# A change to a kernel

A Trainium2 kernel in raw Bass. Each change is traced through the code before it is run; then its result is given, and at the end why.

## The inputs

From the reference program:

~~~python
kernel_name = 'mk_adaln_attn_ffn_d1_seqx_r8_0d0b8c'
~~~

The reference program's inputs, by name, type and shape:

~~~text
x: float32 [64, 32, 512]
itok_B_0_15: int32 [64]
condB_codebook: float32 [64]
L0_cond_weights: float32 [16, 32, 32]
L0_attn_Wq: float32 [512, 4096]
L0_attn_bq: float32 [4096]
L0_attn_Wk: float32 [512, 4096]
L0_attn_bk: float32 [4096]
L0_attn_Wv: float32 [512, 4096]
L0_attn_bv: float32 [4096]
L0_attn_Wo: float32 [4096, 512]
L0_attn_bo: float32 [512]
L0_attn_gq: float32 [4096]
L0_attn_gk: float32 [4096]
L0_cond2_weight: float32 [512, 512]
L0_cond2_scale_log: float32 [512, 4, 1]
L0_cond2_lora_A: float32 [64, 512]
L0_cond2_lora_B: float32 [512, 64]
L0_ffn_A: float32 [8, 16, 512]
L0_ffn_B: float32 [8, 512, 16]
L0_ffn_Wr: float32 [8, 512]
L0_ffn_br: float32 [8]
~~~

## The kernel

This version passes the check below. Parts that the changes do not touch are left out, as marked.

~~~python
from contextlib import ExitStack
import concourse.bass as bass
from concourse import mybir
F32 = mybir.dt.float32
F32R = mybir.dt.float32r
I32 = mybir.dt.int32
ALU = mybir.AluOpType
ACT = mybir.ActivationFunctionType
AX = mybir.AxisListType.X
P = 128
B, C, D = 64, 32, 512
KI = D // P
TOK = B * C
HALF = TOK // 2
NT = TOK // P
NB = P // C
NCH = 4
TC = NT // NCH
CH = TC * P
H = 32
# ... lines 21 to 26 stand in the diff
G = 4
RANK = 64
LORA_SCALE = 32.0 / RANK
NCODE = 64
E_ = 8
R_ = 16
LR = E_ * R_ + E_
# ... lines 34 to 53 left out
def levels_v(s):
# ... lines 55 to 61 stand in the diff
    v_spill = nc.dram_tensor("v_spill", (NP, NT, P, 2 * DH), F32, kind="Internal").ap()
    with ExitStack() as ctx:
        def sb(name, shape, dt=F32):
            return ctx.enter_context(nc.sbuf_tensor(name, shape, dt))
        def sem(name):
            return ctx.enter_context(nc.semaphore(name))
# ... lines 68 to 78 left out
        sl = sb("sl", [P, KI * G])
        ek = sb("ek", [P, KI * G])
        er = sb("er", [P, KI * G])
        ep = sb("ep", [P, KI * G])
# ... lines 83 to 90 stand in the diff
        mx = sb("mx", [P, C])
        rsum = sb("rsum", [P, C])
        rinv = sb("rinv", [P, C])
        wraw = sb("wraw", [P, 2048])
        accr = sb("accr", [P, 4096])
        with ExitStack() as mem_a:
            snap = mem_a.enter_context(nc.sbuf_tensor("snap", [P, 4, 512], F32))
            qreg = mem_a.enter_context(nc.sbuf_tensor("qreg", [P, 4096], F32))
            sqst = mem_a.enter_context(nc.sbuf_tensor("sqst", [P, 5, 512], F32))
            xs_hi = mem_a.enter_context(nc.sbuf_tensor("xs_hi", [P, 7, 2, HALF], F32R))
            xs_lo = mem_a.enter_context(nc.sbuf_tensor("xs_lo", [P, 7, 2, HALF], F32R))
            with ExitStack() as mem_qk:
                wa = mem_qk.enter_context(nc.sbuf_tensor("wa", [P, 4096], F32R))
# ... lines 104 to 107 left out
        with ExitStack() as mem_b:
# ... lines 109 to 115 left out
            low_t_lo = mem_b.enter_context(nc.sbuf_tensor("low_t_lo", [P, CH], F32R))
            wo_main = mem_b.enter_context(nc.sbuf_tensor("wo_main", [P, 14, 2, 1024], F32R))
# ... lines 118 to 127 stand in the diff
        tt = ({j: sqst[:, j, :] for j in (1, 2, 3, 4)},
              {j: qreg[:, 1536 + j * 512:2048 + j * 512] for j in (1, 2, 3, 4)})
        blk = {(name, par): qk[:, (2 * i + par) * 512:(2 * i + par + 1) * 512]
               for i, name in enumerate(("q_lo", "q_hi", "k_lo", "k_hi")) for par in range(2)}
# ... lines 132 to 135 left out
        qv = (qreg[:, 0:1024], accr[:, 0:1024])
# ... lines 137 to 144 stand in the diff
        v_out = {11: vo[:, 0, :], 22: vo[:, 1, :], 21: sqst[:, 0, :], 12: sqst[:, 1, :]}
# ... lines 146 to 170 left out
        bank = [ctx.enter_context(nc.psum_tensor(f"bank{i}", [P, 512], F32)) for i in range(8)]
# ... lines 172 to 179 left out
        def pv_bank(b, r):
            return bank[4 + 2 * (b % 2) + r]
        def pv_part(b, r, h):
            return pv_bank(b, r)[:, h * 256:(h + 1) * 256].rearrange("p (t n) -> p t n", t=TC)
# ... lines 184 to 193 stand in the diff
        ld_code = sem("ld_code")
        ld_quant = [sem("ld_quant0"), sem("ld_quant1")]
# ... lines 196 to 203 left out
        iota_done = sem("iota_done")
        warm_ready = sem("warm_ready")
# ... lines 206 to 211 stand in the diff
        chain = sem("chain")
        mixed = sem("mixed")
        x_act = sem("x_act")
        x_dve = sem("x_dve")
        t_hi = sem("t_hi")
        t_lo = sem("t_lo")
# ... lines 218 to 235 left out
        v_hi = {j: sem(f"v{j}_hi") for j in range(1, 8)}
# ... lines 237 to 242 stand in the diff
        stat_done = sem("stat_done")
# ... lines 244 to 295 left out
        def _(sp):
            def load_x(c):
                sp.dma_start(x_in[c], x_nat[:, c * TC:(c + 1) * TC, :]).then_inc(ld_x[c], 16)
            sp.dma_start(cw, cond_w).then_inc(ld_cond, 16)
# ... lines 300 to 306 left out
            def load_raw(h):
                sp.wait_ge(w_lo[1], h)
                sp.wait_ge(w_lo[4], h)
                sp.wait_ge(s_added[3], h)
# ... lines 311 to 321 stand in the diff
                    sp.wait_ge(w_lo[4], H)
# ... lines 323 to 371 left out
            for s in range(N_QK, N_ST):
# ... lines 373 to 393 left out
                store_v(s, 22, c22_done)
# ... lines 395 to 402 stand in the diff
                    load_v(2)
# ... lines 404 to 461 left out
        def _(pe):
            def warm_up(count):
# ... lines 464 to 492 stand in the diff
            def product(s, j, dst, first):
                k = 0
                if s < N_QK:
                    h, n = s // 2, s % 2
                    for kt in range(2):
                        for lo, xpart in ((0, xs_hi), (0, xs_lo), (1, xs_hi)):
# ... lines 499 to 501 left out
                            ins = pe.matmul(dst[:, :], wa[:, col:col + P], xpart[:, j - 1, kt, n * CH:(n + 1) * CH],
# ... lines 503 to 516 left out
                ins.then_inc(p_done[j], 1)
# ... lines 518 to 531 left out
                    weights_ready(s, j)
# ... lines 533 to 540 stand in the diff
                    pe.wait_ge(c21_done, s - 1)
                product(s, 1, bank_a(s), True)
# ... lines 543 to 581 stand in the diff
                dst = bank[3 + 4 * (h % 2)]
# ... lines 583 to 590 left out
                for n in range(NCH):
                    s, part = 2 * h + n % 2, ("lo", "hi")[n // 2]
                    q, k = blk["q_" + part, s % (3 if part == "lo" else 2)], blk["k_" + part, s % 2]
                    for t in range(TC):
                        for j in range(NB):
                            cols = slice(t * P + j * C, t * P + (j + 1) * C)
                            at = (n * TC + t) * C
                            ins = pe.matmul(dst[j * C:(j + 1) * C, at:at + C], q[:, cols], k[:, cols],
                                            start=True, stop=True)
                ins.then_inc(scored, 1)
            def norm_sums():
                pe.wait_ge(acc_done, N_SQ - SQ_DIRECT)
                pe.wait_ge(kept, H)
                for t in range(NT):
                    for j in range(NB):
                        cols = slice(t * P + j * C, t * P + (j + 1) * C)
                        pe.matmul(bank[3][j * C:(j + 1) * C, t:t + 1], acc[:, 0, cols], ones[:, 0:1], start=True, stop=True)
                for j in range(NB):
                    keys = acc[:, 1, :].rearrange("p (t n) -> p t n", t=NT)[:, :, j * C:(j + 1) * C]
# ... lines 610 to 632 stand in the diff
                    scores(s // 2 - 1)
# ... lines 634 to 639 stand in the diff
                p3(s)
            def pv(b):
# ... lines 642 to 660 left out
                for h in range(2):
                    for t in range(TC):
                        for d in range(2):
                            for r in range(2):
                                rows = slice(r * 64, (r + 1) * 64)
                                out = pv_bank(b, r)[d * 64:(d + 1) * 64, (h * TC + t) * 64:(h * TC + t + 1) * 64]
                                ins = pe.matmul(out, values(b)[rows, t, h * DH + d * 64:h * DH + (d + 1) * 64],
                                                pt[rows, b % 2, h, t, r * 64:(r + 1) * 64], start=True, stop=True)
                ins.then_inc(pv_done, 1)
# ... lines 670 to 672 left out
            for s in range(N_QK, N_ST):
# ... lines 674 to 678 left out
                if s == N_QK + 1:
# ... lines 680 to 685 stand in the diff
                p7(s)
# ... lines 687 to 815 left out
        def _(act):
# ... lines 817 to 822 left out
            def split_qk(g, h):
                col, n, src = {1: (0, 512, 0), 6: (1024, 512, 1024), 7: (2048, 256, 1536), 3: (2560, 256, 1792),
                               4: (3072 + 512 * (h % 2), 256, 768)}[g]
                if g in (1, 4):
                    act.wait_ge(ld_raw, 16 * (h + 1))
                else:
                    act.wait_ge(s_added[{6: 2, 7: 3, 3: 4}[g]], h + 1)
                if g == 4:
                    if h >= 2:
                        act.wait_ge(p_done[4], 2 * h - 2)
                elif h >= 1:
                    act.wait_ge(p_done[{1: 2, 6: 5, 7: 7, 3: 3}[g]], 2 * h)
                act.activation(wa[:, col:col + n], wraw[:, src:src + n], ACT.Copy).then_inc(w_hi[g], 1)
            def split_v(j, q):
# ... lines 837 to 855 left out
                    act.wait_ge(scored, H)
# ... lines 857 to 885 stand in the diff
                    act.wait_ge(c11_done, s)
                if s < N_QK:
                    act.activation(a1, bank_a(s)[:, :], ACT.Identity, bias=vec[:, s // 2, 0:1], scale=1.0).then_inc(a1_kept, 1)
                else:
                    act.activation(a1, bank_a(s)[:, :], ACT.Copy).then_inc(a1_kept, 1)
            def keep_a2(s):
# ... lines 892 to 896 left out
                else:
                    act.activation(a2[s % 2], bank_a(s)[:, :], ACT.Copy).then_inc(a2_kept, 1)
            def keep_a3(s):
# ... lines 900 to 904 left out
                else:
                    act.activation(a3, bank_a(s)[:, :], ACT.Copy).then_inc(a3_kept, 1)
            def square(count, kind, n, src, bias):
                if count <= SQ_DIRECT:
                    dst = acc_of(kind, n)
                else:
                    if count > SQ_DIRECT + 3:
                        act.wait_ge(acc_done, count - SQ_DIRECT - 3)
                    dst = sq_slot(count)
                if bias is None:
                    act.activation(dst, src, ACT.Square).then_inc(sq_ready, 1)
                else:
                    act.activation(dst, src, ACT.Square, bias=bias, scale=1.0).then_inc(sq_ready, 1)
            def gain(name, s, ready):
                q = blk[name, s % (3 if name == "q_lo" else 2)]
                act.activation(q, q, ACT.Copy, scale=vec[:, s // 2, 3:4]).then_inc(ready, 1)
# ... lines 921 to 943 stand in the diff
# ... lines 944 to 950 left out
                if s % 2 == 1 and h + 1 < H:
                    split_qk(6, h + 1)
                elif s % 2 == 0 and s >= 2:
# ... lines 954 to 959 stand in the diff
                    split_v(5, 0)
# ... lines 961 to 966 stand in the diff
                if s % 2 == 0 and s >= 2 and h + 1 < H:
                    split_qk(1, h + 1)
# ... lines 969 to 1092 left out
            def last_keep(half):
                act.wait_ge(logit_kept, half + 1)
                src = last_raw(half)[:, 0:2 * LR].rearrange("p (t n) -> p t n", t=2)
                act.activation(rl[:, 2 * half:2 * half + 2, 0:E_ * R_], src[:, :, 0:E_ * R_], ACT.Copy).then_inc(rl_kept, 1)
            def last_exp(half):
                act.wait_ge(logit_shift, NCH + half)
                part = lex[:, 2 * half:2 * half + 2, :]
                act.activation(part, part, ACT.Exp).then_inc(logit_exp, 1)
# ... lines 1101 to 1111 left out
            last_lowt_hi(1)
# ... lines 1113 to 1119 stand in the diff
            pool.wait_ge(const_done, 2)
            pool.affine_select(out=ident[:, :], in_=ident[:, :], compare_op=ALU.not_equal, fill=1.0,
                               base=0, pattern=[[-1, P]], channel_multiplier=1).then_inc(const_done, 1)
            def add_qk(k, h):
# ... lines 1124 to 1130 left out
                if k == 2:
                    pool.wait_ge(s_added[1], h + 1)
                    pool.tensor_tensor(s2, s1, a11, ALU.subtract).then_inc(s_added[2], 1)
                if k == 3:
                    if h >= 1:
                        pool.wait_ge(w_lo[7], h)
                    pool.tensor_tensor(s3, a11, a21, ALU.subtract).then_inc(s_added[3], 1)
                if k == 4:
# ... lines 1139 to 1141 left out
                    pool.tensor_tensor(s4, a12, s2, ALU.subtract).then_inc(s_added[4], 1)
            def add_v(q, parts=(1, 2)):
                a11, a12, a21, a22 = (wraw[:, i * 512:(i + 1) * 512] for i in range(4))
                s2, s1, s3, s4 = (s_v[:, i * 512:(i + 1) * 512] for i in range(4))
                if 1 in parts:
# ... lines 1147 to 1155 left out
                    pool.tensor_tensor(s2, s1, a11, ALU.subtract).then_inc(sv_added[2], 1)
                if 2 in parts:
                    pool.tensor_tensor(s3, a11, a21, ALU.subtract).then_inc(sv_added[3], 1)
                    pool.wait_ge(sv_added[2], q + 1)
# ... lines 1160 to 1172 stand in the diff
                pool.wait_ge(sq_ready, count)
                if count > SQ_DIRECT + 8:
# ... lines 1175 to 1182 stand in the diff
                if s == N_QK - 1:
# ... lines 1184 to 1199 left out
            def low_v(j, q):
                pool.wait_ge(v_hi[j], q + 1)
                pool.tensor_tensor(wv[:, WV_LO[j]:WV_LO[j] + 512], v_raw[j], wv[:, WV[j]:WV[j] + 512].bitcast(F32),
                                   ALU.subtract).then_inc(v_lo[j], 1)
# ... lines 1204 to 1229 left out
            for b in range(2, STEPS, 2):
# ... lines 1231 to 1238 left out
                if b == 16:
                    pool.wait_ge(b_hi, 1)
                    pool.tensor_tensor(b_part[1], b_sb, b_part[0].bitcast(F32), ALU.subtract).then_inc(b_lo, 1)
        @block.vector
        def _(dve):
            chained = [0]
            def link(ins):
                chained[0] += 1
                ins.then_inc(chain, 1)
                dve.wait_ge(chain, chained[0])
            dve.wait_ge(iota_done, 1)
# ... lines 1250 to 1256 stand in the diff
                dve.wait_ge(w_hi[g], h + 1)
                dve.tensor_tensor(wa[:, col + n:col + 2 * n], wraw[:, src:src + n], wa[:, col:col + n].bitcast(F32),
                                  ALU.subtract).then_inc(w_lo[g], 1)
            def low_v(j):
# ... lines 1261 to 1265 left out
                dve.tensor_tensor(wv[:, WV_LO[j]:WV_LO[j] + 512], v_raw[j], wv[:, WV[j]:WV[j] + 512].bitcast(F32),
                                  ALU.subtract).then_inc(v_lo[j], 1)
            def code_steps():
                dve.wait_ge(ld_code, 32)
                link(dve.tensor_reduce(cbmax[:, 0:1], cb[:, :], AX, ALU.max, apply_absolute_value=True))
                link(dve.tensor_scalar(cbmax[:, 0:1], cbmax[:, 0:1], 1e-8, None, ALU.max))
                link(dve.reciprocal(cbmax[:, 1:2], cbmax[:, 0:1]))
                link(dve.tensor_scalar(cb[:, :], cb[:, :], cbmax[:, 1:2], None, ALU.mult))
                link(dve.tensor_tensor(step[:, 0:NCODE - 1], cb[:, 1:NCODE], cb[:, 0:NCODE - 1], ALU.subtract))
                link(dve.tensor_tensor(thr_t[:, 0:NCODE - 1], cb[:, 1:NCODE], cb[:, 0:NCODE - 1], ALU.add))
                link(dve.memset(thr[:, 0:1], -BIG))
                link(dve.memset(thr[:, NCODE:NCODE + 1], BIG))
                link(dve.tensor_scalar(thr[:, 1:NCODE], thr_t[:, 0:NCODE - 1], 0.5, None, ALU.mult))
# ... lines 1279 to 1284 left out
            def code_scales(part):
# ... lines 1286 to 1298 left out
                link(dve.scalar_tensor_tensor(out=er[:, :], in0=ek[:, :], scalar=-LN2_LO, in1=er[:, :], op0=ALU.mult, op1=ALU.add))
                link(dve.tensor_scalar(ep[:, :], er[:, :], TAYLOR[0], None, ALU.mult))
                for coef in TAYLOR[1:4]:
# ... lines 1302 to 1334 stand in the diff
                dve.wait_ge(lora_done, ob + 1)
                dve.tensor_scalar(kept, bank[7 if ob % 2 else 3][:, :], LORA_SCALE, None, ALU.mult).then_inc(lora_used, 1)
# ... lines 1337 to 1353 left out
            def keep_scores(h):
                dve.wait_ge(scored, h + 1)
                if h == 0:
                    dve.wait_ge(t_lo, 16)
                else:
                    dve.wait_ge(spilled, 16 * h)
                dve.tensor_copy(stage, bank[3 + 4 * (h % 2)][:, :]).then_inc(kept, 1)
            def block_11(s):
                dve.wait_ge(p_done[2], s + 1)
                dve.wait_ge(a1_kept, s + 1)
# ... lines 1364 to 1370 stand in the diff
                        dve.wait_ge(scored, H)
                    else:
                        dve.wait_ge(v_stored[11], 16 * (s - N_QK))
                dve.tensor_tensor(dst, bank_c(s)[:, :], a1, ALU.add).then_inc(c11_done, 1)
            def block_22(s):
                dve.wait_ge(p_done[5], s + 1)
                dve.wait_ge(a3_kept, s + 1)
                if s < N_QK:
                    dst = blk["k_hi", s % 2]
                    if s % 2 == 0:
                        dve.wait_ge(scored, s // 2)
                else:
                    dst = v_out[22]
                    if s > N_QK:
                        dve.wait_ge(v_stored[22], 16 * (s - N_QK))
                dve.tensor_tensor(dst, bank_b(s)[:, :], a3, ALU.add).then_inc(c22_done, 1)
            def block_12(s):
                dve.wait_ge(p_done[3], s + 1)
                dve.wait_ge(a2_kept, s + 1)
                if s < N_QK:
                    dst = blk["q_hi", s % 2]
                else:
                    dst = v_out[12]
                    if s == N_QK:
                        dve.wait_ge(acc_done, N_SQ - SQ_DIRECT)
# ... lines 1396 to 1423 stand in the diff
                if s == 59:
# ... lines 1425 to 1503 left out
            def transpose_p(b):
# ... lines 1505 to 1510 left out
                for j in range(NB):
                    rows = slice(j * C, (j + 1) * C)
                    src = sc[q % 2][rows, (b % 4) * 256:(b % 4 + 1) * 256].rearrange("p (h t k) -> p h t k", h=2, t=TC)
                    ins = dve.transpose(pt[rows, b % 2, :, :, j * C:(j + 1) * C], src)
                ins.then_inc(pt_ready, 1)
            def out_lo(b, r):
                dve.wait_ge(o_hi, 2 * b + r + 1)
                for h in range(2):
                    ins = dve.scalar_tensor_tensor(out=ot_part(ot[:, b % 2, 1, h, :], r), in0=pv_part(b, r, h),
# ... lines 1520 to 1522 left out
                ins.then_inc(o_lo, 1)
            taken = 0
            for s in range(N_QK, N_ST):
                u = s - N_QK
                block_22(s)
                if s + 1 < N_ST:
# ... lines 1529 to 1534 stand in the diff
                if u == 29:
# ... lines 1536 to 1675 left out
def kernel(**inputs):
# ... lines 1677 to 1681 left out
    cols = lambda v: v.reshape(-1, P).T
    slices = lambda w: w.reshape(KI, P, -1).transpose(1, 0, 2)
    wq, wk = (a[f"L0_attn_W{n}"].reshape(KI, P, H, DH).transpose(2, 1, 0, 3) for n in "qk")
    wv = a["L0_attn_Wv"].reshape(KI, P, QUADS, 2, 2 * DH).transpose(2, 1, 3, 0, 4).reshape(QUADS, P, -1)
    wo = a["L0_attn_Wo"].reshape(NP, 2, DH, D).transpose(0, 2, 1, 3).reshape(NP, P, -1)
# ... lines 1687 to 1694 stand in the diff
        "wo": wo,
        "vecs": np.stack([cols(a[f"L0_attn_{n}"]) for n in ("bq", "bk", "bv", "gq", "gk")], axis=2),
        "bo": cols(a["L0_attn_bo"]),
# ... lines 1698 to 1716 left out
~~~

## The check

Each version is built for the chip and then run in the instruction-level simulator with its race detector on. The run must end, and the outputs must be finite and agree with the reference within bounds. A version can fail by a data race, a semaphore race, a deadlock, NaN or inf, wrong values, a read of memory that it has not written, or a refusal by the build. The simulator fills memory that was never written with NaN and refuses most reads of bytes that still belong to an earlier tile. The race detector takes semaphore waits and drains, with what follows from them, as order. Queue order serves between TensorE's matmuls and transposes, except in the row-tile case below; on another engine it does not order a compute instruction's write after an earlier compute instruction's read, whatever the distance. It also counts as data races, when nothing orders them, two engines on one PSUM bank and 32-partition quadrant, reads included; two matmuls from different row tiles of one tiling mode into one bank and quadrant; and two Pool instructions in which different Q7 cores both read or both write the same 16 partitions, the cores being counted from each operand's start partition. A wait on an engine's compute instruction covers its earlier compute instructions. Most reads of SBUF or PSUM bytes last written under another tensor's name are refused, padding included.

## Change 1, to the kernel above

~~~diff
--- before.py
+++ after.py
@@ -21,6 +21,7 @@
 DH = 128
 INNER = H * DH
 S16 = 16
+NG8 = P // S16
 NP = H // 2
 EPS = 1e-6
 SCORE_SCALE = 1.0 / DH ** 0.5
@@ -55,7 +56,7 @@
     u = s - N_QK
     if u < 5 or u >= 28:
         return {3: 1, 4: 2, 28: 1}.get(u, 0)
-    return 3 if u in (23, 27) else (3, 2, 3, 2)[u % 4]
+    return 3 if u in (19, 23) else (3, 2, 3, 2)[u % 4]
 def build(nc, x_nat, x_tr, cond_w, cond_idx, codebook, wqk, wv_in, wo_in, vecs, bo, w2, scale_log,
           lora_a, lora_bt, awr, bmat, br, out_t):
     spill = nc.dram_tensor("score_spill", (H, P, NT * C), F32, kind="Internal").ap()
@@ -83,8 +84,8 @@
         e2i = sb("e2i", [P, KI * G], I32)
         gscale = sb("gscale", [P, KI * G])
         grec = sb("grec", [P, KI * G])
-        idx_i = sb("idx_i", [S16, B], I32)
-        row_i = sb("row_i", [S16, 1], I32)
+        idx_i = sb("idx_i", [P, B], I32)
+        row_i = sb("row_i", [P, NG8], I32)
         qv1n = sb("qv1n", [P, NT])
         qn = sb("qn", [P, NT])
         qn2 = sb("qn2", [P, NT])
@@ -118,10 +119,10 @@
             ot = mem_b.enter_context(nc.sbuf_tensor("ot", [P, 2, 2, 2, CH], F32R))
             wo_tail = mem_b.enter_context(nc.sbuf_tensor("wo_tail", [P, 2, 2, 1024], F32R))
         mixw = qreg[:, 0:2048].rearrange("p (t n) -> p t n", t=NT)
-        cw = qreg[0:S16, 2048:3072]
-        idx_f = qreg[0:S16, 3072:3136]
-        onehot = qreg[0:S16, 3136:3200]
-        row_f = qreg[0:S16, 3200:3201]
+        cw = qreg[:, 2048:2176]
+        pick = qreg[:, 2176:2688].rearrange("p (n b) -> p n b", n=NG8)
+        idx_f = qreg[:, 2688:2752]
+        row_f = qreg[:, 2752:2760]
         x_in = {c: t[:, k * 2048:(k + 1) * 2048].rearrange("p (t f) -> p t f", t=TC)
                 for c, t, k in ((0, qk, 0), (2, qk, 1), (1, accr, 0), (3, accr, 1))}
         b12 = (sqst[:, 0, :], snap[:, 2, :], sqst[:, 0, :], qk[:, 3584:4096])
@@ -137,8 +138,9 @@
         update = (qreg[:, 1024:2048], accr[:, 2048:3072])
         qf = (qreg[:, 2048:3072], accr[:, 1024:2048])
         qm = qreg[:, 3072:4096]
-        la = (qreg[0:RANK, 3072:3584], accr[0:RANK, 3072:3584])
-        lbt = (qreg[0:RANK, 3584:4096], accr[0:RANK, 3584:4096])
+        la = (qreg[:, 3072:3584], accr[:, 3072:3584])
+        lbt = (qreg[:, 3584:4096], accr[:, 3584:4096])
+        lora_pad = (qreg[RANK:P, 3072:4096], accr[RANK:P, 3072:4096])
         s_v = qreg[:, 0:2048]
         v_raw = {j: t[:, k * 512:(k + 1) * 512] for j, t, k in
                  ((1, wraw, 0), (2, wraw, 1), (4, wraw, 3), (6, s_v, 0), (5, s_v, 1), (7, s_v, 2), (3, s_v, 3))}
@@ -184,10 +186,25 @@
         def ot_part(o, r):
             return o.rearrange("p (t r n) -> p r t n", t=TC, r=2)[:, r]
         def mix_bank(g, r):
-            return bank[4 * (g == 1) + r]
-        def mix_block(q, j):
-            src = bank[0][q * C:(q + 1) * C, :].rearrange("p (m t j) -> p j t m", m=C // NB, j=NB)[:, j]
-            return mixw[j * C:(j + 1) * C, :, j * C + q:(j + 1) * C:NB], src
+            return bank[4 * (g == 1) + (2, 0, 1, 3)[r]]
+        def mix_block(j, t0, t1):
+            src = bank[0][j * C:(j + 1) * C, :].rearrange("p (n t) -> p t n", t=NT)[:, t0:t1]
+            return mixw[j * C:(j + 1) * C, t0:t1, j * C:(j + 1) * C], src
+        def mixed_at(g, r):
+            return (1 + g if r in (0, 3) else 3 + g) if g < 2 else (2 * g + 1 if r in (0, 3) else 2 * g + 2)
+        X_ACT = ((0, 0), (1, 0), (0, 3), (1, 3), (0, 1), (1, 1), (0, 2), (1, 2),
+                 (2, 0), (2, 3), (2, 1), (2, 2), (3, 0), (3, 3), (3, 1), (3, 2))
+        X_DVE = ((0, "l1"), (1, "l1"), (0, "l2"), (1, "l2"), (0, "t1"), (1, "t1"), (0, "t2"), (0, "t3"), (0, "t4"), (0, "l3"),
+                 (1, "t2"), (1, "t3"), (1, "t4"), (1, "l3"), (2, "l1"), (2, "l2"), (2, "t1"), (2, "t2"), (2, "t3"), (2, "l3"),
+                 (2, "t4"), (3, "l1"), (3, "l2"), (3, "t1"), (3, "t2"), (3, "t3"), (3, "l3"), (3, "t4"))
+        T_LO = ((0, 5), (1, 5), (0, 6), (1, 6), (0, 7), (1, 7), (0, 4), (1, 4),
+                (2, 5), (2, 6), (3, 5), (3, 6), (2, 7), (3, 7), (2, 4), (3, 4))
+        def x_act_at(g, r):
+            return X_ACT.index((g, r)) + 1
+        def x_dve_at(g, what):
+            return X_DVE.index((g, what)) + 1
+        def t_at(g, slot):
+            return T_LO.index((g, slot)) + 1
         ld_cond = sem("ld_cond")
         ld_x = [sem(f"ld_x{c}") for c in range(NCH)]
         ld_vec = sem("ld_vec")
@@ -206,6 +223,7 @@
         const_done = sem("const_done")
         mix_zero = sem("mix_zero")
         mix_raw = sem("mix_raw")
+        mix_first = sem("mix_first")
         mix_done = sem("mix_done")
         onehot_done = sem("onehot_done")
         vec_ready = sem("vec_ready")
@@ -237,6 +255,7 @@
         v_lo = {j: sem(f"v{j}_lo") for j in range(1, 8)}
         sv_added = {g: sem(f"sv{g}_added") for g in (1, 2, 3, 4)}
         v_stored = {c: sem(f"v_stored{c}") for c in (11, 12, 21, 22)}
+        lora_zero = sem("lora_zero")
         lora_done = sem("lora_done")
         lora_used = sem("lora_used")
         w_eff_done = sem("w_eff_done")
@@ -311,11 +330,11 @@
                 sp.wait_ge(s_added[4], h)
                 sp.dma_start(wraw[:, 0:1024], wqk[h]).then_inc(ld_raw, 16)
             load_raw(1)
-            sp.wait_ge(mixed, 4 * KI)
+            sp.wait_ge(mixed, 2 * KI)
             sp.wait_ge(t_lo, 16)
             sp.dma_start(qv[0], w2[:, 0:1024]).then_inc(ld_quant[0], 16)
-            sp.dma_start(la[0], lora_a).then_inc(ld_quant[0], 16)
-            sp.dma_start(lbt[0], lora_bt).then_inc(ld_quant[0], 16)
+            sp.dma_start(la[0][0:RANK], lora_a).then_inc(ld_quant[0], 16)
+            sp.dma_start(lbt[0][0:RANK], lora_bt).then_inc(ld_quant[0], 16)
             def load_v_raw(g, half):
                 if g == 0 and half == 0:
                     sp.wait_ge(w_lo[1], H)
@@ -395,8 +414,8 @@
                 if u == 1:
                     sp.wait_ge(stat_done, 1)
                     sp.dma_start(qv[1], w2[:, 1024:2048]).then_inc(ld_quant[1], 16)
-                    sp.dma_start(la[1], lora_a).then_inc(ld_quant[1], 16)
-                    sp.dma_start(lbt[1], lora_bt).then_inc(ld_quant[1], 16)
+                    sp.dma_start(la[1][0:RANK], lora_a).then_inc(ld_quant[1], 16)
+                    sp.dma_start(lbt[1][0:RANK], lora_bt).then_inc(ld_quant[1], 16)
                 if s + 1 < N_ST:
                     store_v(s + 1, 11, c11_done)
                 else:
@@ -464,29 +483,47 @@
                 for _ in range(count):
                     pe.matmul(bank[7][:, 0:P], rqk[:, 0:P], rqk[:, 0:P], start=True, stop=True)
             pe.wait_ge(warm_ready, 1)
-            warm_up(6)
+            warm_up(7)
             pe.wait_ge(ld_cond, 32)
             pe.wait_ge(onehot_done, 1)
-            for m in range(C // NB):
-                for q in range(NB):
-                    ins = pe.matmul(bank[0][q * C:(q + 1) * C, m * B:(m + 1) * B], cw[:, (NB * m + q) * C:(NB * m + q + 1) * C],
-                                    onehot, start=True, stop=True)
+            for n in range(C // NG8):
+                for j in range(NB):
+                    ins = pe.matmul(bank[0][j * C:(j + 1) * C, n * P:(n + 1) * P].rearrange("p (n t) -> p n t", t=NT),
+                                    cw[:, n * C:(n + 1) * C], pick[:, :, j * NT:(j + 1) * NT], start=True, stop=True)
             ins.then_inc(mix_raw, 1)
             for i in range(8):
-                q = i % NB
-                pe.matmul(bank[7][q * C:(q + 1) * C, 0:B], cw[:, i * C:(i + 1) * C], onehot, start=True, stop=True)
-            warm_up(7)
-            def mix(g):
-                n, kt = g // 2, g % 2
-                for r, (c, i) in enumerate(((n, kt), (n + 2, kt), (n + 2, kt + 2), (n, kt + 2))):
-                    pe.wait_ge(ld_x[c], 16)
-                    if g >= 2:
-                        pe.wait_ge(x_act, 4 if g == 2 else 12)
-                        pe.wait_ge(x_dve, 7 if g == 2 else 21)
-                    for t in range(TC):
-                        ins = pe.matmul(mix_bank(g, r)[:, t * P:(t + 1) * P], x_in[c][:, t, i * P:(i + 1) * P],
-                                        mixw[:, c * TC + t, :], start=True, stop=True)
-                    ins.then_inc(mixed, 1)
+                j = i % NB
+                pe.matmul(bank[7][j * C:(j + 1) * C, 0:NT], cw[:, 0:C], pick[:, 0, 0:NT], start=True, stop=True)
+            warm_up(2)
+            def mix_tile(g, r, c, i, half):
+                rows = slice(half * 64, (half + 1) * 64)
+                for t in range(TC):
+                    yield (mix_bank(g, r)[:, t * P + half * 64:t * P + (half + 1) * 64], x_in[c][rows, t, i * P:(i + 1) * P],
+                           mixw[rows, c * TC + t, rows])
+            def mix_pass(upper, lower):
+                for a, b in zip(mix_tile(*upper, 0), mix_tile(*lower, 1)):
+                    pe.matmul(*a, start=True, stop=True)
+                    ins = pe.matmul(*b, start=True, stop=True)
+                return ins
+            def mix_chunk(c):
+                part = [(i % 2, (0, 3)[i // 2] if c == 0 else (1, 2)[i // 2], c, i) for i in range(KI)]
+                pe.wait_ge(ld_x[c], 16)
+                pe.wait_ge(mix_first if c == 0 else mix_done, NB)
+                for i in range(KI):
+                    ins = mix_pass(part[i], part[(i + 2) % KI])
+                    if i >= 2:
+                        ins.then_inc(mixed, 1)
+            def mix_group(g):
+                kt = g % 2
+                b11, b12_, b22, b21 = ((g, r, c, i) for r, (c, i) in enumerate(((1, kt), (3, kt), (3, kt + 2), (1, kt + 2))))
+                pe.wait_ge(ld_x[1], 16)
+                pe.wait_ge(ld_x[3], 16)
+                pe.wait_ge(x_act, x_act_at(0 if g == 2 else 2, 2))
+                pe.wait_ge(x_dve, x_dve_at(0, "l3") if g == 2 else x_dve_at(2, "t4"))
+                mix_pass(b11, b21)
+                mix_pass(b12_, b22)
+                mix_pass(b21, b11).then_inc(mixed, 1)
+                mix_pass(b22, b12_).then_inc(mixed, 1)
             def lora(ob):
                 pe.matmul(bank[7 if ob % 2 else 3][:, :], lbt[ob // 2][:, ob * P:(ob + 1) * P], la[ob // 2],
                           start=True, stop=True).then_inc(lora_done, 1)
@@ -533,8 +570,8 @@
             def p1(s):
                 weights(s, 1)
                 if s < 2:
-                    pe.wait_ge(x_act, 8 * s + 5)
-                    pe.wait_ge(x_dve, 14 * s + 9)
+                    pe.wait_ge(x_act, x_act_at(2 * s + 1, 1))
+                    pe.wait_ge(x_dve, x_dve_at(2 * s + 1, "l1"))
                 elif s <= N_QK + 1:
                     pe.wait_ge(sq_ready, sq_k_lo(s - 2))
                 else:
@@ -543,39 +580,43 @@
             def p2(s):
                 weights(s, 2)
                 if s < 2:
-                    pe.wait_ge(x_act, 8 * s + 8)
-                    pe.wait_ge(x_dve, 14 * s + 13)
+                    pe.wait_ge(x_act, x_act_at(2 * s + 1, 3))
+                    pe.wait_ge(x_dve, x_dve_at(2 * s + 1, "t1"))
                 if s >= 2:
                     pe.wait_ge(c11_done, s - 1)
                 product(s, 2, bank_c(s), True)
             def p6(s):
                 weights(s, 6)
                 if s < 2:
-                    pe.wait_ge(t_lo, 8 * s + 7)
+                    pe.wait_ge(t_lo, t_at(2 * s + 1, 6))
                 pe.wait_ge(a1_kept, s + 1)
                 product(s, 6, bank_a(s), False)
             def p5(s):
                 weights(s, 5)
                 if s < 2:
                     pe.wait_ge(w_lo[6], 1)
-                    pe.wait_ge(t_lo, 8 * s + 5)
+                    pe.wait_ge(t_lo, t_at(2 * s + 1, 5))
+                    pe.wait_ge(x_dve, x_dve_at(2 * s + 1, "l3"))
                 if s >= 2:
                     pe.wait_ge(c12_done, s - 1)
                 product(s, 5, bank_b(s), True)
             def p7(s):
                 weights(s, 7)
                 if s < 2:
-                    pe.wait_ge(t_lo, 8 * s + 6)
+                    pe.wait_ge(t_lo, t_at(2 * s + 1, 7))
                 pe.wait_ge(a2_kept, s + 1)
                 product(s, 7, bank_a(s), False)
             def p4(s):
                 weights(s, 4)
                 if s < 2:
-                    pe.wait_ge(t_lo, 8 * s + 8)
+                    pe.wait_ge(t_lo, t_at(2 * s + 1, 4))
                 pe.wait_ge(a3_kept, s + 1)
                 product(s, 4, bank_a(s), False)
             def p3(s):
                 weights(s, 3)
+                if s < 2:
+                    pe.wait_ge(x_act, x_act_at(2 * s + 1, 2))
+                    pe.wait_ge(x_dve, x_dve_at(2 * s + 1, "l3"))
                 pe.wait_ge(c22_done, s + 1)
                 product(s, 3, bank_b(s), False)
             def scores(h):
@@ -610,23 +651,28 @@
                     ins = pe.matmul(bank[7][j * C:(j + 1) * C, :].rearrange("p (t k) -> p t k", t=NT), ones[:, 0:C], keys,
                                     start=True, stop=True)
                 ins.then_inc(stat_done, 1)
-            pe.wait_ge(mix_done, NB * NB)
-            mix(0)
-            mix(1)
-            mix(2)
+            mix_chunk(0)
+            mix_chunk(2)
             p1(0)
             p2(0)
+            mix_group(2)
             for s in range(N_QK):
-                p6(s)
-                p5(s)
                 if s == 0:
+                    p5(s)
+                    p6(s)
                     p7(s)
-                    mix(3)
+                    mix_group(3)
                     p4(s)
                     p3(s)
                     p1(s + 1)
                     p2(s + 1)
                     continue
+                if s == 1:
+                    p5(s)
+                    p6(s)
+                else:
+                    p6(s)
+                    p5(s)
                 p1(s + 1)
                 p7(s)
                 if s % 2 == 0:
@@ -634,6 +680,7 @@
                 p2(s + 1)
                 if s in (3, 4):
                     pe.wait_ge(ld_quant[0], 48)
+                    pe.wait_ge(lora_zero, 1)
                     pe.wait_ge(kept, s - 2)
                     lora(s - 3)
                 p4(s)
@@ -680,6 +727,7 @@
                     norm_sums()
                 if s == N_QK + 2:
                     pe.wait_ge(ld_quant[1], 48)
+                    pe.wait_ge(lora_zero, 2)
                     pe.wait_ge(var_ready, 2)
                     lora(2)
                     lora(3)
@@ -857,29 +905,22 @@
                 act.activation(wv[:, WV[j]:WV[j] + 512], v_raw[j], ACT.Copy).then_inc(v_hi[j], 1)
             act.wait_ge(mix_zero, 1)
             act.wait_ge(mix_raw, 1)
-            for q in (2, 3):
-                for j in range(NB):
-                    dst, src = mix_block(q, j)
-                    act.activation(dst, src, ACT.Copy).then_inc(mix_done, 1)
-            def x_blocks(g):
-                n, kt = g // 2, g % 2
-                cols = slice(n * CH, (n + 1) * CH)
-                act.wait_ge(mixed, 4 * g + 1)
-                act.activation(xs_hi[:, 0, kt, cols], mix_bank(g, 0)[:, :], ACT.Copy).then_inc(x_act, 1)
-                act.wait_ge(mixed, 4 * g + 2)
-                if g >= 2:
-                    act.wait_ge(x_dve, 7 * (g - 2) + 4)
-                act.activation(b12[g], mix_bank(g, 1)[:, :], ACT.Copy).then_inc(x_act, 1)
-                act.wait_ge(mixed, 4 * g + 3)
-                act.activation(xs_hi[:, 2, kt, cols], mix_bank(g, 2)[:, :], ACT.Copy).then_inc(x_act, 1)
-                act.wait_ge(mixed, 4 * g + 4)
-                act.activation(xs_hi[:, 1, kt, cols], mix_bank(g, 3)[:, :], ACT.Copy).then_inc(x_act, 1)
-            def x_differences(g):
-                n, kt = g // 2, g % 2
-                cols = slice(n * CH, (n + 1) * CH)
-                for j, slot, made in ((1, 5, 2), (3, 7, 4), (2, 6, 5), (4, 4, 7)):
-                    act.wait_ge(x_dve, 7 * g + made)
-                    act.activation(xs_hi[:, slot - 1, kt, cols], tt[g % 2][j], ACT.Copy).then_inc(t_hi, 1)
+            for t0, t1, ready in ((0, TC, mix_first), (TC, NT, mix_done)):
+                for j in (2, 3):
+                    dst, src = mix_block(j, t0, t1)
+                    act.activation(dst, src, ACT.Copy).then_inc(ready, 1)
+            def x_block(g, r):
+                kt, cols = g % 2, slice(g // 2 * CH, (g // 2 + 1) * CH)
+                act.wait_ge(mixed, mixed_at(g, r))
+                if r == 1 and g == 2:
+                    act.wait_ge(x_dve, x_dve_at(0, "t3"))
+                dst = b12[g] if r == 1 else xs_hi[:, {0: 0, 2: 2, 3: 1}[r], kt, cols]
+                act.activation(dst, mix_bank(g, r)[:, :], ACT.Copy).then_inc(x_act, 1)
+            def difference(g, slot):
+                kt, cols = g % 2, slice(g // 2 * CH, (g // 2 + 1) * CH)
+                j = {5: 1, 6: 2, 7: 3, 4: 4}[slot]
+                act.wait_ge(x_dve, x_dve_at(g, f"t{j}"))
+                act.activation(xs_hi[:, slot - 1, kt, cols], tt[g % 2][j], ACT.Copy).then_inc(t_hi, 1)
             def keep_a1(s):
                 act.wait_ge(p_done[1], s + 1)
                 if s >= 1:
@@ -921,23 +962,43 @@
             def last_q(s):
                 act.wait_ge(c12_done, s + 1)
                 square(sq_q_hi(s), 0, s % 2 + 2, blk["q_hi", s % 2], None)
+            x_block(0, 0)
+            x_block(1, 0)
+            x_block(0, 3)
+            x_block(1, 3)
+            x_block(0, 1)
+            split_qk(1, 0)
+            x_block(1, 1)
+            x_block(0, 2)
+            difference(0, 5)
+            difference(1, 5)
+            x_block(1, 2)
+            split_qk(6, 0)
+            difference(0, 6)
             act.wait_ge(ld_vec, 16)
-            x_blocks(0)
-            split_qk(1, 0)
-            x_differences(0)
-            x_blocks(1)
-            split_qk(6, 0)
+            keep_a1(0)
+            difference(1, 6)
             split_qk(7, 0)
-            x_differences(1)
-            keep_a1(0)
-            x_blocks(2)
+            difference(0, 7)
+            difference(1, 7)
+            x_block(2, 0)
+            x_block(2, 3)
+            x_block(2, 1)
+            x_block(2, 2)
+            split_qk(4, 0)
             keep_a2(0)
-            split_qk(4, 0)
+            difference(0, 4)
+            difference(1, 4)
             split_qk(3, 0)
-            x_differences(2)
+            difference(2, 5)
             keep_a3(0)
-            x_blocks(3)
-            x_differences(3)
+            difference(2, 6)
+            x_block(3, 0)
+            x_block(3, 3)
+            x_block(3, 1)
+            x_block(3, 2)
+            difference(3, 5)
+            difference(3, 6)
             act.wait_ge(vec_ready, 1)
             for s in range(N_QK):
                 if s >= 1:
@@ -954,6 +1015,9 @@
                     split_qk(3, h)
                 if s >= 1:
                     keep_a3(s)
+                else:
+                    difference(2, 7)
+                    difference(3, 7)
                 if s % 2 == 1 and h + 1 < H:
                     split_qk(7, h + 1)
                 if s == N_QK - 1:
@@ -961,6 +1025,8 @@
                     split_v(6, 0)
                 keep_a1(s + 1)
                 if s == 0:
+                    difference(2, 4)
+                    difference(3, 4)
                     split_qk(1, 1)
                 act.wait_ge(c22_done, s + 1)
                 square(sq_k_hi(s), 1, s % 2 + 2, blk["k_hi", s % 2], None)
@@ -1113,7 +1179,7 @@
         @block.gpsimd
         def _(pool):
             pool.memset(rqk[:, 0:P], 1.0).then_inc(warm_ready, 1)
-            pool.iota(row_i[:, :], pattern=[[0, 1]], base=0, channel_multiplier=1).then_inc(iota_done, 1)
+            pool.iota(row_i[:, :], pattern=[[-1, NG8]], base=0, channel_multiplier=1).then_inc(iota_done, 1)
             pool.memset(ones[:, :], 1.0).then_inc(const_done, 1)
             pool.memset(mixw, 0.0).then_inc(mix_zero, 1)
             pool.memset(ident[:, :], 0.0).then_inc(const_done, 1)
@@ -1160,13 +1226,11 @@
                     pool.tensor_tensor(s4, a12, s2, ALU.subtract).then_inc(sv_added[4], 1)
             for k in (1, 2, 3, 4):
                 add_qk(k, 0)
-            def t_low(g):
-                n, kt = g // 2, g % 2
-                cols = slice(n * CH, (n + 1) * CH)
-                for i, (j, slot) in enumerate(((1, 5), (3, 7), (2, 6), (4, 4))):
-                    pool.wait_ge(t_hi, 4 * g + i + 1)
-                    pool.tensor_tensor(xs_lo[:, slot - 1, kt, cols], tt[g % 2][j], xs_hi[:, slot - 1, kt, cols].bitcast(F32),
-                                       ALU.subtract).then_inc(t_lo, 1)
+            def t_low(g, slot):
+                kt, cols = g % 2, slice(g // 2 * CH, (g // 2 + 1) * CH)
+                pool.wait_ge(t_hi, t_at(g, slot))
+                pool.tensor_tensor(xs_lo[:, slot - 1, kt, cols], tt[g % 2][{5: 1, 6: 2, 7: 3, 4: 4}[slot]],
+                                   xs_hi[:, slot - 1, kt, cols].bitcast(F32), ALU.subtract).then_inc(t_lo, 1)
             def add_square(count, kind, n):
                 if count <= SQ_DIRECT:
                     return
@@ -1175,8 +1239,8 @@
                     pool.wait_ge(acc_done, count - SQ_DIRECT - 8)
                 a = acc_of(kind, n)
                 pool.tensor_tensor(a, a, sq_slot(count), ALU.add).then_inc(acc_done, 1)
-            for g in range(4):
-                t_low(g)
+            for g, slot in T_LO:
+                t_low(g, slot)
             for s in range(N_QK):
                 if s >= 1:
                     add_square(sq_q_hi(s - 1), 0, (s - 1) % 2 + 2)
@@ -1250,7 +1314,9 @@
             link(dve.tensor_copy(row_f, row_i[:, :]))
             dve.wait_ge(ld_cond, 32)
             link(dve.tensor_copy(idx_f, idx_i[:, :]))
-            dve.tensor_scalar(onehot, idx_f, row_f, None, ALU.is_equal).then_inc(onehot_done, 1)
+            dve.scalar_tensor_tensor(out=pick, in0=idx_f.unsqueeze(1).broadcast_to([P, NG8, B]), scalar=float(NG8),
+                                     in1=row_f.unsqueeze(2).broadcast_to([P, NG8, B]), op0=ALU.mult, op1=ALU.is_equal)\
+               .then_inc(onehot_done, 1)
             def low_qk(g, h):
                 col, n, src = {1: (0, 512, 0), 6: (1024, 512, 1024), 7: (2048, 256, 1536), 3: (2560, 256, 1792),
                                4: (3072 + 512 * (h % 2), 256, 768)}[g]
@@ -1302,33 +1368,34 @@
                     link(dve.scalar_tensor_tensor(out=ep[:, :], in0=ep[:, :], scalar=coef, in1=er[:, :], op0=ALU.add, op1=ALU.mult))
             dve.wait_ge(mix_raw, 1)
             dve.wait_ge(mix_zero, 1)
-            for q in (0, 1):
-                for j in range(NB):
-                    dst, src = mix_block(q, j)
-                    dve.tensor_copy(dst, src).then_inc(mix_done, 1)
-            def x_blocks(g):
-                n, kt = g // 2, g % 2
-                cols = slice(n * CH, (n + 1) * CH)
-                m11, m22, m21 = mix_bank(g, 0)[:, :], mix_bank(g, 2)[:, :], mix_bank(g, 3)[:, :]
-                def low(slot, src):
-                    dve.tensor_tensor(xs_lo[:, slot - 1, kt, cols], src, xs_hi[:, slot - 1, kt, cols].bitcast(F32),
-                                      ALU.subtract).then_inc(x_dve, 1)
-                diff = tt[g % 2]
+            for t0, t1, ready in ((0, TC, mix_first), (TC, NT, mix_done)):
+                for j in (0, 1):
+                    dst, src = mix_block(j, t0, t1)
+                    dve.tensor_copy(dst, src).then_inc(ready, 1)
+            def x_low(g, r):
+                kt, cols = g % 2, slice(g // 2 * CH, (g // 2 + 1) * CH)
+                slot = {0: 0, 2: 2, 3: 1}[r]
+                dve.wait_ge(x_act, x_act_at(g, r))
+                dve.tensor_tensor(xs_lo[:, slot, kt, cols], mix_bank(g, r)[:, :], xs_hi[:, slot, kt, cols].bitcast(F32),
+                                  ALU.subtract).then_inc(x_dve, 1)
+            def difference(g, j):
+                t = tt[g % 2]
                 if g >= 2:
-                    dve.wait_ge(t_lo, 4 * (g - 1))
-                dve.wait_ge(x_act, 4 * g + 1)
-                low(1, m11)
-                dve.wait_ge(x_act, 4 * g + 2)
-                dve.tensor_tensor(diff[1], b12[g], m11, ALU.subtract).then_inc(x_dve, 1)
-                dve.wait_ge(x_act, 4 * g + 3)
-                low(3, m22)
-                dve.tensor_tensor(diff[3], m22, b12[g], ALU.subtract).then_inc(x_dve, 1)
-                dve.wait_ge(x_dve, 7 * g + 2)
-                dve.tensor_tensor(diff[2], m22, diff[1], ALU.subtract).then_inc(x_dve, 1)
-                dve.wait_ge(x_act, 4 * g + 4)
-                low(2, m21)
-                dve.wait_ge(x_dve, 7 * g + 5)
-                dve.tensor_tensor(diff[4], m21, diff[2], ALU.subtract).then_inc(x_dve, 1)
+                    dve.wait_ge(t_lo, t_at(g - 2, {1: 5, 2: 6, 3: 7, 4: 4}[j]))
+                if j == 1:
+                    dve.wait_ge(x_act, x_act_at(g, 1))
+                    a, b = b12[g], mix_bank(g, 0)[:, :]
+                elif j == 3:
+                    dve.wait_ge(x_act, x_act_at(g, 2))
+                    a, b = mix_bank(g, 2)[:, :], b12[g]
+                elif j == 2:
+                    dve.wait_ge(x_act, x_act_at(g, 2))
+                    dve.wait_ge(x_dve, x_dve_at(g, "t1"))
+                    a, b = mix_bank(g, 2)[:, :], t[1]
+                else:
+                    dve.wait_ge(x_dve, x_dve_at(g, "t2"))
+                    a, b = mix_bank(g, 3)[:, :], t[2]
+                dve.tensor_tensor(t[j], a, b, ALU.subtract).then_inc(x_dve, 1)
             def normalised(ob):
                 half, at = ob // 2, slice((ob % 2) * D, (ob % 2 + 1) * D)
                 rows, kept = qv[half][:, at], update[half][:, at]
@@ -1364,7 +1431,7 @@
                 if s < N_QK:
                     dst = blk["q_lo", s % 3]
                     if s == 2:
-                        dve.wait_ge(t_lo, 12)
+                        dve.wait_ge(t_lo, t_at(2, 7))
                 else:
                     dst = v_out[11]
                     if s == N_QK:
@@ -1396,28 +1463,52 @@
                     else:
                         dve.wait_ge(v_stored[12], 16 * (s - N_QK))
                 dve.tensor_tensor(dst, bank_b(s)[:, :], a2[s % 2], ALU.add).then_inc(c12_done, 1)
-            x_blocks(0)
+            x_low(0, 0)
+            x_low(1, 0)
+            x_low(0, 3)
+            x_low(1, 3)
+            difference(0, 1)
             low_qk(1, 0)
-            x_blocks(1)
+            difference(1, 1)
+            for j in (2, 3, 4):
+                difference(0, j)
+            x_low(0, 2)
+            difference(1, 2)
             low_qk(6, 0)
+            difference(1, 3)
+            difference(1, 4)
+            x_low(1, 2)
             low_qk(7, 0)
-            block_11(0)
-            x_blocks(2)
-            low_qk(4, 0)
-            low_qk(3, 0)
-            block_22(0)
-            x_blocks(3)
             dve.wait_ge(ld_vec, 16)
             dve.tensor_tensor(vec[:, :, 3], vec[:, :, 3], vec[:, :, 4], ALU.mult).then_inc(vec_ready, 1)
-            code_steps()
+            block_11(0)
+            x_low(2, 0)
+            x_low(2, 3)
+            difference(2, 1)
+            low_qk(4, 0)
+            difference(2, 2)
+            low_qk(3, 0)
+            difference(2, 3)
+            x_low(2, 2)
+            difference(2, 4)
+            block_22(0)
+            x_low(3, 0)
+            x_low(3, 3)
+            for j in (1, 2, 3):
+                difference(3, j)
+            x_low(3, 2)
+            difference(3, 4)
             taken = 0
             for s in range(N_QK):
                 h = s // 2
                 if s >= 1:
                     block_12(s - 1)
                 if s == 1:
+                    code_steps()
+                if s == 2:
                     code_order(NCODE // 2)
-                if s == 2:
+                    dve.wait_ge(t_lo, 16)
+                    dve.memset(lora_pad[0], 0.0).then_inc(lora_zero, 1)
                     code_scales(0)
                 if s == 5:
                     first_level(0)
@@ -1529,6 +1620,7 @@
                     block_11(s + 1)
                 if u == 1:
                     variances()
+                    dve.memset(lora_pad[1], 0.0).then_inc(lora_zero, 1)
                 if u == 2:
                     dve.wait_ge(ld_quant[1], 48)
                     normalised(2)
@@ -1687,8 +1779,8 @@
     laid = {
         "x_nat": x.transpose(1, 0, 2),
         "x_tr": slices(x.reshape(TOK, D).T),
-        "cond_w": a["L0_cond_weights"].transpose(0, 2, 1).reshape(S16, -1),
-        "cond_idx": np.broadcast_to(a["itok_B_0_15"], (S16, B)),
+        "cond_w": a["L0_cond_weights"].transpose(0, 2, 1).reshape(S16, C // NG8, NG8, C).transpose(0, 2, 1, 3).reshape(P, -1),
+        "cond_idx": np.broadcast_to(a["itok_B_0_15"].reshape(NT, NB).T.reshape(-1), (P, B)),
         "codebook": np.broadcast_to(a["condB_codebook"], (P, NCODE)),
         "wqk": np.concatenate([wq, wk], axis=2).reshape(H, P, -1),
         "wv": wv,
~~~

### Trace

1. Hunks in order.
 - `NG8 = 8`.
 - `levels_v` moves an extra level from u=27 to u=19.
 - `idx_i` and `row_i` widen to 128 partitions.
 - `cw`, `pick`, `idx_f` and `row_f` are new views of `qreg` 2048:2760.
 - `la` and `lbt` become 128 rows, with `lora_pad`.
 - `mix_bank` becomes (2,0,1,3), `mix_block` is rewritten, and `mixed_at`, `X_ACT`, `X_DVE` and `T_LO` are new.
 - Semaphores `mix_first` and `lora_zero` are added.
 - SP waits on `mixed` at 8.
 - PE builds the mix weights with K=128, then mixes in 64-row halves (`mix_pass`, `mix_chunk`, `mix_group`). Waits in p1 to p7 change and p5/p6 swap for s<2.
 - ACT, Pool and DVE streams are reordered.
 - `code_steps` moves, pad memsets are added and the host layouts change.

2. Do the condition weights still select correctly? Iota gives p-e in `row_i[p,e]`. `pick[p,e,b]` is 1 when 8*idx[b] = p-e, so p = 8*idx+e. The host row s*8+e, column n*32+k, holds transposed W[s, 8n+e, k]. The output at column n*128+e*16+t is therefore m=8n+e for tile t. `mix_block` reads "p (n t) -> p t n" with 32 m values and writes `mixw[j*C+k, t, j*C+m]`. The host order j*16+t holds itok[4t+j]. The values match the old ones. The views end at 2176, 2688, 2752 and 2760, with no overlap and clear of `mixw`. Both operands of the compare are waited through `link`.

3. Are counts and issue orders consistent? ACT issues (0,0),(1,0),(0,3),(1,3),(0,1),(1,1),(0,2),(1,2), then groups 2 and 3, exactly `X_ACT`. DVE issues l1,l1,l2,l2,t1,t1,t2,t3,t4,l3, then t2,t3,t4,l3 for g=1, then l1,l2,t1,t2,t3,l3,t4 twice, which is 28 entries of `X_DVE`. ACT's differences run (0,5) first and (3,4) sixteenth, as in `T_LO`. `mixed` gets 2 from each chunk and 2 from each group, 8 in total, equal to `2 * KI`. For g=2, r=0 gives 5 and r=1 gives 6, the two signalled passes.

4. Can the first trip hang? `p1(0)` needs x_act 6 and x_dve 2, both ahead of any PE-dependent entry except the mixes. `mix_group(2)` needs x_act 7 and x_dve 10, ahead of `block_11(0)`. `mix_group(3)` needs x_act 12 and x_dve 21. DVE reaches 21 after `low_qk(3,0)`, whose `w_hi[3]` ACT issues after `keep_a2(0)`, and that needs `p6(0)`, which PE has issued. `difference(2,4)` on DVE needs t_lo 7, from Pool's `t_low(0,4)`, which follows ACT's `difference(0,4)`. `p4(1)` needs t_lo 16, from Pool's `t_low(3,4)`, which follows ACT's `difference(3,4)` in s=0. No cycle appears.

5. Are reused PSUM banks released? Group 0 sits in banks 2, 0, 1 and 3. Their last readers are t1 (5), ACT (0,1), l3 (10) and t4 (9), so x_dve 10 and x_act 7 release all four for group 2. x_dve 21 and x_act 12 do the same for group 3. Bank 0's raw weights are released to chunk 2 by `mix_done` at 4. The definitions of `bank_a`, `bank_b` and `bank_c` are left out. The waits fit banks 4, 6 and 5 for s=0.

6. Do the padded LoRA operands read written bytes? `lora_pad[0]` is zeroed on DVE after `dve.wait_ge(t_lo, 16)`, past every reader of `tt[1]`. DMA fills rows 0:64 and PE waits on `lora_zero`. The second pad follows `variances()`, whose waits are left out. The first pad closes.

7. `b12[2]` shares `sqst[:,0]` with `b12[0]`. ACT waits x_dve_at(0,"t3")=8, which follows both t1 and t3. `q_lo` slot 2 now waits t_lo 13 instead of 12. Its location is left out, so safety against `tt[0][4]`, read at 15, stays open.

8. Which row tiles write which bank? `mix_tile` takes `rows = slice(half * 64, (half + 1) * 64)` and writes all 128 partitions of a bank. Half 0 is row tile 0 and half 1 is row tile 64, in one mode (K=64, M=128). For chunk 0:
 - pass 0: upper part0 into bank 2, lower part2 into bank 3;
 - pass 1: upper part1 into bank 6, lower part3 into bank 7;
 - pass 2: upper part2 into bank 3, lower part0 into bank 2;
 - pass 3: upper part3 into bank 7, lower part1 into bank 6.
 Within a pass the banks differ. Bank 2, all four quadrants, is written from row tile 0 in pass 0 and from row tile 64 in pass 2.

9. What orders pass 0's upper matmuls before pass 2's lower ones? `mix_chunk` waits on `ld_x[c]` and on `mix_first` or `mix_done` once, before `for i in range(KI)`, and nothing inside the loop waits. `ins.then_inc(mixed, 1)` at i>=2 is not waited on by PE. The columns differ (0:64 against 64:128 of each t), but the rule goes by bank and quadrant. The Trainium skill's PSUM page says different row tiles may not access one bank at the same time and leaves the synchronisation to software. The check says queue order does not serve across row tiles.

10. Could the intervening pass supply the order? Pass 1's upper matmul shares row tile 0 with pass 0's upper, so on the array it follows it, and the Trainium skill's TensorE page reports matmuls starting and ending in program order. That makes a real overlap unlikely. It is still queue order across row tiles when pass 2's lower matmul is reached, and the check excludes that order. A detector that credits same-tile serialisation plus in-order start would accept it.

11. `mix_group` repeats the pattern. `mix_pass(b11, b21)` writes bank 2 from row tile 0, and `mix_pass(b21, b11)` writes bank 2 from row tile 64, with only b12/b22 between. By contrast `pv` gives each r its own bank through `pv_bank(b, r)`.

12. Weighing: values, counts, waits and first-trip progress hold. The first fault met is bank 2 in chunk 0, pass 0 against pass 2, with no semaphore between two row tiles. It stands on every schedule if the stated rule is applied whatever the distance. The doubt is whether the pass between counts as order. The q_lo wait at 13 ranks second. The forecast is a data race.

Verdict before the run: it fails with a data race (chance of passing: 43 in 100).

### Result

The version failed with a data race.

~~~text
PsumBankConflict: PSUM bank conflict (core 0): PE WRITE(bank3) and the earlier PE WRITE(bank3) both use PSUM bank 3, partitions 0-31, and nothing orders them: the earlier instruction is PE instruction #41 and engine PE is only synchronized with PE instructions through #23. PSUM collision: two Tensor Engine matmuls from different row tiles (stationary operands at SBUF partitions 64 and 0, tiling mode 64x128) write the same PSUM bank quadrant (partitions 0-127 and 0-127) without ordering. The PE array runs different row tiles of one tiling mode concurrently; on trn2 this is NRT error 1004 (PSUM_COLLISION) at 4 or more fp32 columns per matmul and silently wrong sums at 1-2 columns.
Prior Instruction I-898 :  PE Matmult out=[dt.float32@bank3_set+448:[[512, 128], [1, 64]]] in=[dt.float32@qreg_set+262592:[[4096, 64], [1, 64]], dt.float32@qk_set+263936:[[4096, 64], [1, 128]]] start_tensor_calc=True stop_tensor_calc=True tile_size=(64, 128) tile_position=(64, 0) 
Current Instruction I-907 :  PE Matmult out=[dt.float32@bank3_set:[[512, 128], [1, 64]]] in=[dt.float32@qreg_set:[[4096, 64], [1, 64]], dt.float32@qk_set+256:[[4096, 64], [1, 128]]] start_tensor_calc=True stop_tensor_calc=True tile_size=(64, 128) tile_position=(0, 0) 
~~~

## Trying a fix

Steps 8, 9 and 11 found it. I-898, tile position 64, is pass 0's last lower matmul into bank3; I-907, position 0, is pass 2's first upper one. PE needs a completion wait before the halves swap banks, in `mix_chunk` and `mix_group` alike.

~~~diff
--- before.py
+++ after.py
@@ -225,4 +225,5 @@
         mix_raw = sem("mix_raw")
         mix_first = sem("mix_first")
+        mix_turn = sem("mix_turn")
         mix_done = sem("mix_done")
         onehot_done = sem("onehot_done")
@@ -512,4 +513,7 @@
                 for i in range(KI):
                     ins = mix_pass(part[i], part[(i + 2) % KI])
+                    if i == 1:
+                        ins.then_inc(mix_turn, 1)
+                        pe.wait_ge(mix_turn, 1 if c == 0 else 2)
                     if i >= 2:
                         ins.then_inc(mixed, 1)
@@ -522,5 +526,6 @@
                 pe.wait_ge(x_dve, x_dve_at(0, "l3") if g == 2 else x_dve_at(2, "t4"))
                 mix_pass(b11, b21)
-                mix_pass(b12_, b22)
+                mix_pass(b12_, b22).then_inc(mix_turn, 1)
+                pe.wait_ge(mix_turn, g + 1)
                 mix_pass(b21, b11).then_inc(mixed, 1)
                 mix_pass(b22, b12_).then_inc(mixed, 1)
~~~

The second pass's last matmul signals `mix_turn`, and its wait covers both earlier passes before either row tile takes the other's banks. Counts run 1, 2, 3, 4 over chunks 0 and 2 and groups 2 and 3, each awaited before the next increment. `mixed` keeps its counts, and PE waits only for matmuls already issued. One more semaphore is a small risk; a later fault in the reordered streams or left-out buffer places is the larger one. Chance of passing: 79 in 100.

The patched version passed the check.

The run confirms that completion order between the second and third passes satisfies the check; the patched version was not run on a chip. The patch cures the fault and keeps the 64-row halves. Its single wait is somewhat wide: the third pass needs only the first one done, and the second is needed only before the fourth. A wait per pass would order no more than that. No run tested the `mix_group` hunk alone.

## Why change 1 failed

The deciding rule is in the message, in the stated check and in the Trainium skill's PSUM page: different row tiles may not write one bank at once, and software must order them. The original `mix` used all 128 rows, so its products had a single row tile, and queue order served.

Harm on a chip is unclear (not run). The page and the message give error 1004 for overlapping matmuls, but eight matmuls separate these two, and the TensorE page measured starts and ends in program order.

The trace in hindsight. The cause was right. Steps 8 and 9 decided it, with the 64-row tiles, the bank table and the lack of any wait inside the loop.

Step 12 is false in "The first fault met is bank 2 in chunk 0". Each pass issues its upper matmul first, so pass 2 reaches bank 3 first, against pass 0's lower half. Step 8's own table shows this.

The result settles step 10's doubt: the intervening pass gives the checker no order. Step 11's group pattern is the same fault; no run reported it, and the patched version adds a wait there.

Step 7's doubt on `q_lo` rested on a left-out location. That wait stands unchanged in the patched version, and the check raised nothing. Steps 4, 5 and 6 lean partly on left-out waits and bank definitions.

To carry over. When a matmul is split into row tiles, list which row tile writes each PSUM bank and quadrant in issue order. Wherever the row tile that writes one bank and quadrant changes within one tiling mode, the earlier matmul's completion must be ordered before the later one, by a wait that covers it, directly or through other engines' waits, or by an explicit drain, even with matmuls to other banks in between.
